# Layer 3 computed with edges on partitions, its bias folded into the last layer, window-row loads issued by ScalarE, more source-sorted blocks, and a reordered step schedule

A Trainium2 kernel in raw Bass, reviewed for correctness before it was run.

## The reference

~~~python
import numpy as np
import jax
import jax.numpy as jnp
def _softmax(x, axis=-1):
    return jax.nn.softmax(x, axis=axis)
def _gelu(x):
    return jax.nn.gelu(x, approximate=True)
def _silu(x):
    return jax.nn.silu(x)
def _sigmoid(x):
    return jax.nn.sigmoid(x)
def _layernorm(x, axis=-1, eps=1e-05):
    m = jnp.mean(x, axis=axis, keepdims=True)
    v = jnp.var(x, axis=axis, keepdims=True)
    return (x - m) / jnp.sqrt(v + eps)
def _scatter_add(tgt, idx, src, axis=0):
    return tgt.at[idx].add(src)
def _segment_sum(src, seg, n):
    return jax.ops.segment_sum(src, seg, n)
kernel_name = 'mk_gnn_resnorm_d1_gnn_r8_349c8b'
def setup_inputs(seed: int=0):
    np.random.seed(seed)
    _w = jnp.asarray
    def _rec_inputs():
        import jax
        import jax.numpy as jnp
        _gk = jax.random.key(seed)
        x = -0.0005121 + 1.001 * jax.random.normal(jax.random.fold_in(_gk, 1), (12500, 32), jnp.float32)
        src = jax.random.randint(jax.random.fold_in(_gk, 2), (200000,), 0, 12500, jnp.int32)
        dst = jax.random.randint(jax.random.fold_in(_gk, 3), (200000,), 0, 12500, jnp.int32)
        _o = jnp.argsort(dst, stable=True)
        src = src[_o]
        dst = dst[_o]
        edge_attr_4 = 0.000398945 + 1.00003 * jax.random.normal(jax.random.fold_in(_gk, 11), (200000, 4), jnp.float32)
        return (x, src, dst, edge_attr_4)
    x, src, dst, edge_attr_4 = _rec_inputs()
    def _L0_gnn_setup():
        import jax, jax.numpy as jnp
        import numpy as np
        N_NODES = 12500
        N_EDGES = 200000
        IN_DIM = 32
        HID = 64
        OUT_DIM = 32
        EDGE_DIM = 4
        key = jax.random.key(seed)
        ks = jax.random.split(key, 12)
        x = jax.random.normal(ks[0], (N_NODES, IN_DIM), dtype=jnp.float32)
        edge_index = jax.random.randint(ks[1], (2, N_EDGES), 0, N_NODES, dtype=jnp.int32)
        edge_attr = jax.random.normal(ks[2], (N_EDGES, EDGE_DIM), dtype=jnp.float32)
        def lin(k, fan_in, fan_out):
            kw, kb = jax.random.split(k)
            bound = 1.0 / np.sqrt(fan_in)
            W = jax.random.uniform(kw, (fan_in, fan_out), minval=-bound, maxval=bound, dtype=jnp.float32)
            b = jax.random.uniform(kb, (fan_out,), minval=-bound, maxval=bound, dtype=jnp.float32)
            return (W, b)
        W1, b1 = lin(ks[3], 2 * IN_DIM, HID)
        W2, b2 = lin(ks[4], HID, 2 * HID)
        W3, b3 = lin(ks[5], 2 * HID, HID)
        W4, b4 = lin(ks[6], HID, OUT_DIM)
        return {'x': x, 'edge_index': edge_index, 'edge_attr': edge_attr, 'W1': W1, 'b1': b1, 'W2': W2, 'b2': b2, 'W3': W3, 'b3': b3, 'W4': W4, 'b4': b4}
    _L0_gnn_all = _L0_gnn_setup()
    _L0_gnn_in = {k: v for k, v in _L0_gnn_all.items() if k in ('W1', 'b1', 'W2', 'b2', 'W3', 'b3', 'W4', 'b4')}
    del _L0_gnn_all
    return {'x': x, 'src': src, 'dst': dst, 'edge_attr_4': edge_attr_4, 'L0_gnn_W1': _L0_gnn_in['W1'], 'L0_gnn_b1': _L0_gnn_in['b1'], 'L0_gnn_W2': _L0_gnn_in['W2'], 'L0_gnn_b2': _L0_gnn_in['b2'], 'L0_gnn_W3': _L0_gnn_in['W3'], 'L0_gnn_b3': _L0_gnn_in['b3'], 'L0_gnn_W4': _L0_gnn_in['W4'], 'L0_gnn_b4': _L0_gnn_in['b4']}
def reference(x, src, dst, edge_attr_4, L0_gnn_W1, L0_gnn_b1, L0_gnn_W2, L0_gnn_b2, L0_gnn_W3, L0_gnn_b3, L0_gnn_W4, L0_gnn_b4):
    import jax
    import jax.numpy as jnp
    def _L0_gnn_ref(x, edge_index, edge_attr, W1, b1, W2, b2, W3, b3, W4, b4):
        import jax, jax.numpy as jnp
        import numpy as np
        N_NODES = 12500
        N_EDGES = 200000
        IN_DIM = 32
        HID = 64
        OUT_DIM = 32
        EDGE_DIM = 4
        j_idx = edge_index[0]
        i_idx = edge_index[1]
        x_j = x[j_idx]
        x_i = x[i_idx]
        msg = jnp.concatenate([x_i, x_j - x_i], axis=-1)
        h = jax.nn.relu(msg @ W1 + b1)
        h = jax.nn.relu(h @ W2 + b2)
        h = jax.nn.relu(h @ W3 + b3)
        m = h @ W4 + b4
        s = jax.ops.segment_sum(m, i_idx, num_segments=N_NODES)
        cnt = jax.ops.segment_sum(jnp.ones((m.shape[0],), m.dtype), i_idx, num_segments=N_NODES)
        return s / jnp.maximum(cnt, 1.0)[:, None]
    edge_index = jnp.stack([src, dst])
    x = _layernorm(x + _L0_gnn_ref(x, edge_index, edge_attr_4, L0_gnn_W1, L0_gnn_b1, L0_gnn_W2, L0_gnn_b2, L0_gnn_W3, L0_gnn_b3, L0_gnn_W4, L0_gnn_b4), axis=-1)
    return x
_drawn_inputs = setup_inputs
def setup_inputs(seed=0):
    import zlib
    import numpy as np
    out = dict(_drawn_inputs(seed))
    spreads = {}
    factors = {'L0_gnn_W1': 2.815, 'L0_gnn_b1': 8.0, 'L0_gnn_b2': 5.433, 'L0_gnn_b3': 2.688}
    for name, (base, spread) in spreads.items():
        noise = np.random.default_rng([zlib.crc32(name.encode()), seed]).standard_normal(out[name].shape)
        drawn = base * np.exp(spread * noise) if base else spread * noise
        out[name] = jnp.asarray(drawn.astype(out[name].dtype))
    for name, factor in factors.items():
        out[name] = (out[name] * factor).astype(out[name].dtype)
    return out
~~~

## The kernel before

This version passed the check below.

Parts that the change does not touch are left out, as marked.

~~~python
import concourse.bass as bass
from concourse import mybir
from contextlib import ExitStack
import math
F32 = mybir.dt.float32
BF16 = mybir.dt.bfloat16
I32 = mybir.dt.int32
I16 = mybir.dt.int16
ALU = mybir.AluOpType
ACT = mybir.ActivationFunctionType
AX = mybir.AxisListType
N, E = 12500, 200000
D, H1, H2, H3 = 32, 64, 128, 64
O = 32
P = 128
EPS = 1e-5
T = P
UT = 4
UE = UT * T
PT = 2 * UT
PE2 = PT * T
S_N = -(-E // PE2)
WIN = 84
KN = WIN // 2
K3 = 3 * KN
XP = 3 * D
SB = 52
HALVES = 64
GB = S_N - SB
B0 = SB * PE2
LP = GB // 2
LC = 2 * PE2
LT = LC // T
FULL = (E - B0) // T
HALF = E - B0 - FULL * T
GATHERS = FULL + 1
LAST = GATHERS - (GB - 1) * PT
TAILE = E - B0 - (GB - 1) * PE2
GT = GB * PT
SBL = -(-GT // T)
LISTS = 2 * SBL * T + 2 * LC
STEPS = []
AHEAD = 4
HALF_STEP, PARTS_STEP = 0, 1
FIRST_SORTED, LAST_SORTED = AHEAD + 3, S_N - 8
SORTED_AT = [FIRST_SORTED + k * (LAST_SORTED - FIRST_SORTED) // (SB - 1) for k in range(SB)]
# ... lines 47 to 51 left out
NB = -(-N // P)
SPREAD = 4.5
# ... lines 54 to 57 left out
WINDOWS = [(edge_of(P * a, -1), edge_of(P * a + P, 1)) for a in range(NB)]
CN, VCN = 8, 5
AT = [0]
for c, e in WINDOWS:
    AT.append(AT[-1] + e - c)
CHUNK = [round(NB * 0)]
# ... lines 64 to 66 left out
CW = [AT[CHUNK[n + 1]] - AT[CHUNK[n]] for n in range(CN)]
WC = max(CW)
QE, QN = 8, 5
PIECES = [(0, 1, 2), (3, 4, 5), (6, 7)]
LO = [min(a for a in range(NB) if WINDOWS[a][0] <= p < WINDOWS[a][1]) for p in range(PE2)]
HI = [max(a for a in range(NB) if WINDOWS[a][0] <= p < WINDOWS[a][1]) for p in range(PE2)]
assert all(WINDOWS[a][0] <= p < WINDOWS[a][1] for p in range(PE2) for a in range(LO[p], HI[p] + 1))
TURNS = NB
NROT = NB * P
LIFT = 1000.0
SHIFT = 14
NPAD = N + WIN
R = 10
RX = 3
PLAIN = 5
PB = 512 // LP
YC = 16
YG = 7
NP = 125
NC = N // NP
CH = 512 // O
CHUNKS = [(CH * n, CH) for n in range(NC // CH)] + [(NC - NC % CH, NC % CH)]
LAG = 2
XH = 2
XQ = 4
UP = 2 * UT // 2
BASES = SB + UP * LP
C_ID = 0
C_IOTA = C_ID + P
C_OFF = C_IOTA + KN + WIN
C_PID = C_OFF + 2
C_BLK = C_PID + 1
C_END = C_BLK + NB
def build(nc, x, src, dst, W1, b1, W2, b2, W3, b3, W4, b4, consts, bounds, out):
# ... lines 101 to 103 left out
    with ctx:
        def sb(name, shape, dt):
            return ctx.enter_context(nc.sbuf_tensor(name, shape, dt))
        def sem(name):
            return ctx.enter_context(nc.semaphore(name))
# ... lines 109 to 115 left out
        x_rows = nc.dram_tensor("x_rows", (2 * NROT, 3, D), BF16, kind="Internal").ap()
        z_rows = nc.dram_tensor("z_rows", (N, H1), F32, kind="Internal").ap()
        y_rows = nc.dram_tensor("y_rows", (NPAD, 3, H1), BF16, kind="Internal").ap()
        x_turned = nc.dram_tensor("x_turned", (NROT, 3, D), BF16, kind="Internal").ap()
        dst_rows = nc.dram_tensor("dst_rows", (SB * PE2 + LP * LC,), I16, kind="Internal").ap()
        src_rows = nc.dram_tensor("src_rows", (SB, AT[NB]), I16, kind="Internal").ap()
# ... lines 122 to 137 left out
        w3s = sb("w3s", [H2, H3], F32)
        w4s = sb("w4s", [H3 + 1, O], F32)
        w4mean = sb("w4mean", [H3 + 1, 1], F32)
        b1s = sb("b1s", [P, 1], F32)
        b2s = sb("b2s", [H2, 1], F32)
        b3s = sb("b3s", [P, 1], F32)
        ring_at = 4 * PT * WIN + 4 * PE2
        ring = ring_at // 2
        region = sb("region", [P, ring + max(2 * NC * D + 4 * PE2, (QE + QN) * WC // 2 + 1)], F32)
        region16 = region[:, :].bitcast(I16)
        onehot = part(region, 0, (2, PT, WIN))
        pick = part(region[:, :].bitcast(BF16), 4 * PT * WIN, (2, 2, PE2))[0:K3, :, :, :]
        rel16 = part(region16, 0, (LC,))[0:LP, :]
# ... lines 151 to 187 left out
        WORK = 6 * UE + UE * 2 + 2 * UE + 2 * PT * (H3 + 1)
        work = sb("work", [P, WORK], F32)
        h1 = part(work, 0, (2, UE))
        h2 = part(work, 2 * UE, (2, 2, UE))
        xcat = part(work, 6 * UE, (2, UE))
        x16 = part(work[:, :].bitcast(BF16), 12 * UE, (2, UE))
        h3 = part(work, 8 * UE, (2, UE))
        h3t = part(work, 10 * UE, (2, PT * (H3 + 1))).rearrange("p v (t h f) -> p v t h f", t=UT, h=2)
        z_new = [part(work, n * 5 * UE, (YC, H1))[0:NP, :, :] for n in range(2)]
        y_new = [part(work[:, :].bitcast(BF16), n * 10 * UE + 4 * UE, (YC, 3, H1))[0:NP, :, :, :] for n in range(2)]
        y_res = part(work, 10 * UE, (YC, H1))[0:NP, :, :]
        x_t = sb("x_t", [P, 2, 4, NP], F32)
        xj = sb("xj", [P, R, UT, 2, 2 * D], F32)
# ... lines 201 to 205 left out
        zq = part(region, 0, (NC, O))[0:NP, :, :]
        wide = part(xj.rearrange("p r t h f -> p (r t h f)"), 0, (2, CH // 4, NP))
        xmean = sb("xmean", [NP, NC], F32)
        eps = sb("eps", [NP, 1], F32)
        ps = ctx.enter_context(nc.psum_tensor("ps", [P, 8, 512], F32))
        XBANK = (0, 7)
        p_x, p_h1, p_h3 = ps[:, 0, :], ps[:, 1, :], ps[:, 4, :]
        p_h2 = ps[:, 2:4, :]
        p_ht = ps[:, 5, :]
        p_agg = ps[0:H3 + 1, 6, 0:WIN]
        p_xt = ps[:, 7, 0:4 * NP].rearrange("p (t n) -> p t n", t=4)
        p_zy = ps[0:NP, 3:7, :]
        p_base = ps[0:1, 2, 512 - BASES:512]
        p_few = ps[0:1, 7, 0:LP + 2 * SB]
        p_turns = ps[:, 7, 511:512]
# ... lines 221 to 258 left out
        s_masked, s_maskT, s_maskc = sem("sorted_dst_masked"), sem("sorted_dst_transposed"), sem("sorted_dst_copied")
        s_hot, s_block, s_unit0 = sem("source_onehots"), sem("chunks_selected"), sem("unit0_selected")
        s_turned = sem("rows_transposed")
        s_x2 = sem("x_in_once_more")
        s_l1 = [sem(f"layer1_unit{n}") for n in range(2)]
        s_l2 = [sem(f"layer2_unit{n}") for n in range(2)]
        s_l3, s_ht, s_agg = sem("layer3"), sem("layer3_turned"), sem("window_summed")
        s_h3a = sem("layer3_copied_by_scalar")
        s_pick, s_oh, s_h3c, s_acc = sem("pick_built"), sem("onehot_built"), sem("layer3_copied"), sem("sums_added")
        s_xc = [sem(f"x_copied_unit{n}") for n in range(2)]
        s_moved, s_centre = sem("windows_moved"), sem("centring_chain")
        s_r1, s_r3 = sem("relu1"), sem("relu3")
        s_r2 = [sem(f"relu2_unit{n}") for n in range(2)]
        s_tables = sem("tables_of_next_pass")
        s_arrive = sem("pass_arrived")
        per_pass = range(s_gath[0].num, s_arrive.num + 1)
        s_open = sem("pass_open")
        s_begun = sem("gathers_begun")
        s_strip = [sem(f"messages_in_strip{i}") for i in range(4)]
        s_wide, s_count = sem("messages_copied"), sem("counts_in")
        block = ctx.enter_context(nc.Block())
        def is_sorted(s):
            return STEPS[s] < SB
        def sorted_by(s):
            return sum(1 for n in range(s + 1) if is_sorted(n))
        GSTEP = [s for s in range(S_N) if not is_sorted(s)]
        SSTEP = [s for s in range(S_N) if is_sorted(s)]
        def gathers_of(g):
            return PT if g < GB - 1 else LAST
        def gathered_by(g):
            return 16 * sum(gathers_of(t) for t in range(g % R, g + 1, R))
        def base_at(s, h):
            n = STEPS[s]
            g = n - SB
# ... lines 293 to 305 left out
        def width(g):
            return min(YC, NC - g * YC)
        def rows_stored(eng, rows):
            for n in range(2):
                eng.wait_ge(rows[n], 2 * 16 * len(range(n, YG, 2)))
        def layer3_copied(eng, s):
            if s < AHEAD - 2:
                eng.wait_ge(s_h3a, s + 1)
            else:
                eng.wait_ge(s_h3c, s + 3 - AHEAD)
        def even_rows(n):
            return slice(0, n // 16 * 16), slice(n // 16 * 16, n)
        def piece(h):
            return slice(h * NC // XH, (h + 1) * NC // XH)
        def end_of_pass(eng, off):
            eng.sem_inc(s_arrive, 1)
            eng.wait_ge(s_open, off + WIN)
        @block.sync
        def _(sp):
# ... lines 325 to 328 left out
            sp.dma_start(src_i[0:FULL - fb * T, fb, :], tiled[fb * T:FULL, :]).then_inc(s_src, 16)
            sp.dma_start(src_i[FULL - fb * T:FULL - fb * T + 1, fb, 0:HALF], src[E - HALF:E].unsqueeze(0)).then_inc(s_src, 16)
            body = dst[B0:B0 + (LP - 1) * LC].rearrange("(p e) -> p e", e=LC)
            for rows in even_rows(LP - 1):
                sp.dma_start(dst_i[rows, :], body[rows, :]).then_inc(s_dst, 16)
            a = E - B0 - (LP - 1) * LC
            lastp = dst_i[LP - 1:LP, :]
            sp.dma_start(lastp[:, 0:a], dst[B0 + (LP - 1) * LC:E].unsqueeze(0)).then_inc(s_dst, 16)
            sp.dma_start(lastp[:, a:a + 2 * TAILE].rearrange("p (h e) -> p h e", e=TAILE),
                         dst[E - TAILE:E].unsqueeze(0).unsqueeze(0).to_broadcast([1, 2, TAILE])).then_inc(s_dst, 16)
            sp.dma_start(lastp[:, a + 2 * TAILE:LC], dst[E - HALF:E].unsqueeze(0)).then_inc(s_dst, 16)
            for v, t, full, done in ((dst, s_dst_i, True, s_sdst), (src, s_src_i, False, s_ssrc)):
                halves = v[0:HALVES * PE2].rearrange("(p h e) -> p h e", h=2, e=UE)
                for h in range(2):
                    rows = slice(h * HALVES, (h + 1) * HALVES)
                    sp.dma_start(t[rows, 0:UE], halves[:, h, :]).then_inc(done, 16)
                    if full:
                        sp.dma_start(t[rows, UE:PE2], halves[:, 1 - h, :]).then_inc(done, 16)
            sp.wait_ge(s_wz, 1)
            for h in range(2):
                r, c = 2 * D * h, H1 * h
                sp.dma_start(w1big[r:r + D, c:c + H1], W1[D:2 * D, :]).then_inc(s_w, 16)
                sp.dma_start(w2s[h * H1:(h + 1) * H1, :], W2).then_inc(s_w, 16)
                sp.dma_start(b1s[h * H1:(h + 1) * H1, :], b1.rearrange("(n a) -> n a", a=1)).then_inc(s_w, 16)
                sp.dma_start(b3s[h * H3:(h + 1) * H3, :], b3.rearrange("(n a) -> n a", a=1)).then_inc(s_w, 16)
            for k in range(3):
                sp.dma_start(w1par[k * D:(k + 1) * D, :], W1[D:2 * D, :]).then_inc(s_w, 16)
            sp.dma_start(w3s[:, :], W3).then_inc(s_w, 16)
            sp.dma_start(b2s[:, :], b2.rearrange("(n a) -> n a", a=1)).then_inc(s_w, 16)
            sp.wait_ge(s_w4z, 1)
            sp.dma_start(w4s[0:H3, 0:O], W4).then_inc(s_w, 16)
            sp.dma_start(w4s[H3:H3 + 1, 0:O], b4.rearrange("(a n) -> a n", a=1)).then_inc(s_w, 16)
            sp.wait_ge(s_set, 1)
            sp.dma_start(y_rows[N:NPAD, :, :].rearrange("n k f -> n (k f)"), zpad[:, :]).then_inc(s_ypad, 16)
            sp.dma_start(x_rows[N:NROT, :, :].rearrange("n k f -> n (k f)"), zpad[0:NROT - N, 0:XP]).then_inc(s_xst, 16)
            for g in range(YG):
# ... lines 365 to 370 left out
                for rows in even_rows(NP):
                    sp.dma_start(y_rows[0:N, :, :].rearrange("(p c) k f -> p c (k f)", p=NP)[rows, at, :],
                                 y_new[g % 2][rows, 0:w, :, :].rearrange("p c k f -> p c (k f)")).then_inc(s_yst[g % 2], 16)
                if g == 0:
                    sp.wait_ge(s_rel16, 1)
# ... lines 376 to 378 left out
                if g == 1:
                    sp.wait_ge(s_keys, 1)
                    for n, v in enumerate((bound_lo, bound_hi)):
                        sp.dma_start(v[0:SB, :], bounds[n, :].unsqueeze(0).to_broadcast([SB, PE2])).then_inc(s_bound, 16)
            def load_blocks(rows):
                sp.dma_start(xb, rows.rearrange("(a p) k f -> p a (k f)", p=P)).then_inc(s_xb, 16)
            sp.wait_ge(s_base, 1)
            def load_dst(s):
                u, n = s % RX, STEPS[s]
                if s >= RX:
                    sp.wait_ge(s_pick, s - RX + 1)
                if n == 0:
                    sp.wait_ge(s_sorted_st, 16)
                sp.dma_start(dstb[:, u, :], dst_rows[n * PE2:(n + 1) * PE2].unsqueeze(0).to_broadcast([K3, PE2]))\
                    .then_inc(s_dwin[u], 16)
            def load_rows(s):
                u = s % RX
                if s >= RX:
                    for h in range(2):
                        sp.wait_ge(s_l1[h], s - RX + 1)
                if is_sorted(s):
                    first = sp.value_load(base_i[0:1, base_at(s, 0):base_at(s, 0) + 1], min_val=0, max_val=N)
                    sp.dma_start(ywin[:, u, :, :], y_rows[bass.ds(first, WIN), :, :].rearrange(
                        "(k n) c f -> (n c) k f", k=2)).then_inc(s_ywin[u], 16)
                else:
                    for h in range(2):
                        first = sp.value_load(base_i[0:1, base_at(s, h):base_at(s, h) + 1], min_val=0, max_val=N)
                        sp.dma_start(ywin[:, u, h, :], y_rows[bass.ds(first, KN), :, :].rearrange("n c f -> (n c) f"))\
                            .then_inc(s_ywin[u], 16)
            def store_windows(c):
                if c < VCN:
                    sp.wait_ge(s_stage_v, c + 1)
                else:
                    sp.wait_ge(s_stage, c - VCN + 1)
                a, b = AT[CHUNK[c]], AT[CHUNK[c + 1]]
                sp.dma_start(src_rows[:, a:b], stage[0:SB, a:b]).then_inc(s_stage_st, 16)
            def load_windows(b, c):
# ... lines 416 to 420 left out
                    sp.wait_ge(s_hot, q - QE + 1)
                sp.dma_start(spread[:, q % QE, 0:CW[c]], src_rows[b:b + 1, AT[CHUNK[c]]:AT[CHUNK[c + 1]]]
                             .to_broadcast([P, CW[c]])).then_inc(s_spread[q % QE], 16)
            def load_first():
                for s in range(RX):
                    load_dst(s)
                    load_rows(s)
            def step(s):
                for lead in range(3):
                    if s + lead < S_N and is_sorted(s + lead) and STEPS[s + lead] + 1 < SB:
                        for c in PIECES[2 - lead]:
                            load_windows(STEPS[s + lead] + 1, c)
                if s + RX < S_N:
                    load_dst(s + RX)
                    load_rows(s + RX)
                if s == AHEAD:
                    for c in range(CN):
                        store_windows(c)
                    for c in range(CN):
                        load_windows(0, c)
                if s == SSTEP[-1] + 1:
                    sp.wait_ge(s_block, CN * SB)
                    for rows in even_rows(NP):
                        sp.dma_start(x_nat[rows, :], x.rearrange("(p c) f -> p (c f)", p=NP)[rows, :]).then_inc(s_x2, 16)
            sp.wait_ge(s_dst_st, 2 * 16)
            sp.wait_ge(s_ypad, 16)
            rows_stored(sp, s_yst)
            load_first()
            for s in range(AHEAD):
                if s == AHEAD - 1:
                    sp.wait_ge(s_cast, 1)
                    sp.dma_start(dst_rows[0:B0].rearrange("(p e) -> p e", e=PE2), rel16s[:, :]).then_inc(s_sorted_st, 16)
                step(s)
                if s == HALF_STEP:
                    sp.wait_ge(s_half, 1)
                    sp.dma_start(key0[0:SB, 0:UE], key0[HALVES:HALVES + SB, UE:PE2]).then_inc(s_across, 16)
                if s == PARTS_STEP:
                    for h in range(XH):
# ... lines 459 to 548 left out
        def _(act):
# ... lines 550 to 577 left out
            def split_more(g):
                act.wait_ge(s_yres, g + 1)
                nc.scalar.activation(y_new[g % 2][:, 0:width(g), 1, :], y_res[:, 0:width(g), :], ACT.Copy).then_inc(s_ymid, 1)
            def copy_turned(g):
                act.wait_ge(s_xt, g + 1)
                if g >= 2:
                    for i in range(4):
                        act.wait_ge(s_zy4[i], g - 1)
                nc.scalar.activation(x_t[:, g % 2, 0:width(g) // 4, :], p_xt[:, 0:width(g) // 4, :], ACT.Copy).then_inc(s_xtc, 1)
            copy_turned(0)
            for g in range(YG):
                if g + 1 < YG:
                    copy_turned(g + 1)
                split_rows(g)
                if g == 0:
                    act.wait_ge(s_rel, 1)
                    nc.scalar.activation(rel16, rel_f, ACT.Copy).then_inc(s_rel16, 1)
                split_more(g)
            act.wait_ge(s_w, 15 * 16)
            act.wait_ge(s_set, 2)
            def window_sources(c):
                for a in range(CHUNK[c], CHUNK[c + 1]):
                    c0, c1 = WINDOWS[a]
                    done = nc.scalar.activation(stage[0:SB, AT[a]:AT[a + 1]], src16[:, c0:c1], ACT.Identity,
                                                bias=blk[0:SB, a:a + 1])
                done.then_inc(s_stage, 1)
            def copy_x(s):
                act.wait_ge(s_unit0, sorted_by(s))
                if s >= 1:
                    act.wait_ge(s_l1[0], s)
                nc.scalar.activation(x16[0:XP, 0, :], ps[0:XP, XBANK[0], :], ACT.Copy).then_inc(s_xc[0], 1)
            def copy_plain(s):
                act.wait_ge(s_turned, gathered_in(s))
                if s >= 1:
                    for h in range(2):
                        act.wait_ge(s_l1[h], s)
                nc.scalar.activation(xcat[:, 0, :], p_x, ACT.Copy).then_inc(s_xc[0], 1)
            def relu1(s):
                v = s % 2
                if not is_sorted(s):
                    act.wait_ge(s_turned, gathered_in(s))
                for h in range(2):
                    act.wait_ge(s_l1[h], s + 1)
                if s >= 2:
                    act.wait_ge(s_l2[0], s - 1)
                    act.wait_ge(s_l2[1], s - 1)
                nc.scalar.activation(h1[:, v, :], p_h1, ACT.Relu, bias=b1s[:, 0:1]).then_inc(s_r1, 1)
            def relu2(s):
                v = s % 2
                for h in range(2):
                    act.wait_ge(s_l2[h], s + 1)
                    if s >= 2:
                        act.wait_ge(s_l3, 2 * (s - 1))
                    nc.scalar.activation(h2[:, v, h, :], p_h2[:, h, :], ACT.Relu, bias=b2s[:, 0:1]).then_inc(s_r2[h], 1)
            def relu3(s):
                v = s % 2
                act.wait_ge(s_l3, 2 * (s + 1))
                if s >= 2:
                    act.wait_ge(s_ht, s - 1)
                nc.scalar.activation(h3[:, v, :], p_h3, ACT.Relu, bias=b3s[:, 0:1]).then_inc(s_r3, 1)
            def copy_layer3(s):
                act.wait_ge(s_ht, s + 1)
                if s >= 2:
                    act.wait_ge(s_agg, s - 1)
                nc.scalar.activation(h3t[:, s % 2, :, :, 0:H3], p_ht.rearrange("p (t h f) -> p t h f", t=UT, h=2), ACT.Copy)\
                    .then_inc(s_h3a, 1)
            def step(s):
                if s < S_N and is_plain(s):
                    copy_plain(s)
                if s >= 1:
                    relu2(s - 1)
                if s < S_N and is_sorted(s):
                    copy_x(s)
                if s < S_N:
                    relu1(s)
                if 2 <= s < AHEAD:
                    copy_layer3(s - 2)
                if s >= 1:
                    relu3(s - 1)
            for s in range(AHEAD):
                step(s)
                if s == 0:
                    act.wait_ge(s_lists, 1)
                    nc.scalar.activation(sums[:, 0:LISTS], zero[0:H3 + 1, 0:1].to_broadcast([H3 + 1, LISTS]),
                                         ACT.Copy).then_inc(s_sum0, 1)
                if s == 0:
                    for h in range(XH):
                        nc.scalar.activation(x_parts[0:NP, piece(h), 0, :], xv[:, piece(h), :], ACT.Copy).then_inc(s_hi, 1)
                if s == 1:
                    for h in range(XH):
                        act.wait_ge(s_res, h + 1)
                        nc.scalar.activation(x_parts[0:NP, piece(h), 1, :], rv[:, piece(h), :], ACT.Copy).then_inc(s_mid, 1)
                if s == AHEAD - 1:
                    act.wait_ge(s_rowi, 1)
                    nc.scalar.activation(rel16s[:, :], key1[0:SB, :].bitcast(I32), ACT.Copy).then_inc(s_cast, 1)
                    act.wait_ge(s_srci, 1)
                    nc.scalar.activation(src16[:, :], scr0.bitcast(I32), ACT.Copy).then_inc(s_cast, 1)
            act.wait_ge(s_end, 1)
            end = act.value_load(passes_end[0:1, 0:1], min_val=1, max_val=2 * TURNS * NPAD)
            with act.Fori(0, end, WIN) as off:
# ... lines 678 to 680 left out
                    window_sources(c)
                for s in range(AHEAD, S_N + 1):
                    step(s)
                with act.If(off + WIN < end):
                    end_of_pass(act, off)
                    act.sem_inc(s_begun, 1)
                    for s in range(AHEAD):
                        step(s)
            def root(n):
                c0, w = CHUNKS[n]
                act.wait_ge(s_var, n + 1)
                nc.scalar.activation(std[:, c0:c0 + w], var[:, c0:c0 + w], ACT.Sqrt, bias=eps[:, 0:1],
                                     scale=1.0 / O).then_inc(s_std, 1)
# ... lines 694 to 715 left out
        def _(pe):
# ... lines 717 to 850 left out
            def selected_layer1(s):
                free_layer1(s)
                for h in range(2):
                    pe.wait_ge(s_xc[h], copies_by(s) if h == 0 else sorted_by(s))
                for k in range(3):
                    for h in range(2):
# ... lines 857 to 859 left out
            def layer2(s):
                pe.wait_ge(s_r1, s + 1)
                for h in range(2):
                    if s >= 1:
                        pe.wait_ge(s_r2[h], s)
                    r = h * H1
                    nc.tensor.matmul(p_h2[:, h, :], w2s[r:r + H1, :], h1[r:r + H1, s % 2, :],
                                     start=True, stop=True).then_inc(s_l2[h], 1)
            def layer3(s):
                if s >= 1:
                    pe.wait_ge(s_r3, s)
                for h in range(2):
                    pe.wait_ge(s_r2[h], s + 1)
                    nc.tensor.matmul(p_h3[h * H3:(h + 1) * H3, :], w3s[:, :], h2[:, s % 2, h, :],
                                     start=True, stop=True).then_inc(s_l3, 1)
            def turn_layer3(s):
                pe.wait_ge(s_r3, s + 1)
                if s >= 1:
                    layer3_copied(pe, s - 1)
                for t in range(UT):
                    turned = nc.tensor.transpose(p_ht[:, t * T:(t + 1) * T], h3[:, s % 2, t * T:(t + 1) * T], ident)
                turned.then_inc(s_ht, 1)
            def sum_window(s):
                v = s % 2
                layer3_copied(pe, s)
                pe.wait_ge(s_oh, s + 1)
                if s >= 1:
                    pe.wait_ge(s_acc, added_by(s - 1))
                for j in range(PT):
# ... lines 889 to 892 left out
                    else:
                        summed = nc.tensor.matmul(p_agg[:, h * KN:(h + 1) * KN], h3t[:, v, t, h, :], onehot[:, v, j, 0:KN],
                                                  start=t == 0, stop=t == UT - 1)
                summed.then_inc(s_agg, 1)
            def stay_busy(n):
                for k in range(n):
                    nc.tensor.matmul(ps[0:XP, 0, :], xb[:, 0, :], x_p[:, 0:512], start=True, stop=True)
            def step(s):
                if s < S_N:
                    if is_sorted(s):
                        selected_x(s, 2)
                    elif is_plain(s):
                        plain_x(s)
                    else:
                        gathered_x(s)
                stay_busy({S_N + 1: 3}.get(s, 0))
                if 2 <= s <= S_N + 1:
                    turn_layer3(s - 2)
                stay_busy({S_N: 4, S_N + 1: 2, S_N + 2: 8}.get(s, 0))
                if s >= 3:
                    sum_window(s - 3)
                for lead in (1, 2):
                    if s >= AHEAD and s + lead < S_N and is_sorted(s + lead):
                        selected_x(s + lead, 2 - lead)
                if s < S_N and is_sorted(s):
                    selected_layer1(s)
                if 1 <= s <= S_N:
                    layer3(s - 1)
                if s < S_N:
                    layer2(s)
            for s in range(AHEAD):
                step(s)
            pe.wait_ge(s_widep, 2)
            pe.wait_ge(s_missp, 1)
            nc.tensor.transpose(p_few[:, 0:LP], wide_g[:, :], ident[0:LP, 0:LP])
            nc.tensor.transpose(p_few[:, LP:LP + SB], wide_s[0:SB, :], ident[0:SB, 0:SB])
            nc.tensor.transpose(p_few[:, LP + SB:LP + 2 * SB], miss_s[:, :], ident[0:SB, 0:SB]).then_inc(s_fewT, 1)
            pe.wait_ge(s_turns, 1)
            nc.tensor.matmul(p_turns, ones[:, :], few[0:1, 3:4], start=True, stop=True).then_inc(s_turnsT, 1)
            pe.wait_ge(s_end, 1)
            end = pe.value_load(passes_end[0:1, 0:1], min_val=1, max_val=2 * TURNS * NPAD)
            with pe.Fori(0, end, WIN) as off:
                turn_masked()
                for s in range(AHEAD, S_N + 3):
                    step(s)
                with pe.If(off + WIN < end):
                    end_of_pass(pe, off)
                    pe.sem_inc(s_begun, 1)
                    for s in range(AHEAD):
                        step(s)
            by_node = sums[:, 0:N].rearrange("f (p c) -> f p c", c=NC)
            def messages(n):
# ... lines 945 to 947 left out
                for i in range(4):
                    at = c0 + i * (w // 4)
                    nc.tensor.matmul(ps[i * O:(i + 1) * O, n % 2, 0:w // 4 * NP], w4s[:, :], by_node[:, :, at:at + w // 4],
                                     start=True, stop=True).then_inc(s_strip[i], 1)
            def turn_messages(n):
                pe.wait_ge(s_wide, n + 1)
# ... lines 954 to 969 left out
        def _(dve):
# ... lines 971 to 1026 left out
                        dst_rel[:, SB * PT:S_N * PT].rearrange("e (p b) -> e b p", b=LT)[:, k * PB:k * PB + n, :],
                        ps[:, k, 0:n * LP].rearrange("e (b p) -> e b p", p=LP))
                link(placed)
                nc.vector.memset(dst_rel[HALF:P, SB * PT + GATHERS - 1:SB * PT + GATHERS], -1.0)
                nc.vector.memset(dst_rel[:, SB * PT + GATHERS:S_N * PT], -1.0)
            def weights():
                dve.wait_ge(s_w, 15 * 16)
                w = w1par[0:XP, :]
                link(nc.vector.tensor_copy(w1p[0:XP, 0, :], w))
                link(nc.vector.tensor_tensor(w, w, w1p[0:XP, 0, :], ALU.subtract))
                link(nc.vector.tensor_copy(w1p[0:XP, 1, :], w))
                nc.vector.tensor_tensor(w1p[0:XP, 2, :], w, w1p[0:XP, 1, :], ALU.subtract)
                link(nc.vector.tensor_reduce(w4mean[:, :], w4s[:, 0:O], AX.X, ALU.add))
                link(nc.vector.tensor_scalar(w4mean[:, :], w4mean[:, :], -1.0 / O, None, ALU.mult))
                nc.vector.tensor_scalar(w4s[:, 0:O], w4s[:, 0:O], w4mean[:, 0:1], None, ALU.add).then_inc(s_ready, 1)
            def subtract_part0(h):
                dve.wait_ge(s_hi, h + 1)
                nc.vector.tensor_tensor(rv[:, piece(h), :], xv[:, piece(h), :], x_parts[0:NP, piece(h), 0, :],
                                        ALU.subtract).then_inc(s_res, 1)
            def subtract_part1(h):
                dve.wait_ge(s_mid, h + 1)
                nc.vector.tensor_tensor(x_parts[0:NP, piece(h), 2, :], rv[:, piece(h), :], x_parts[0:NP, piece(h), 1, :],
                                        ALU.subtract).then_inc(s_lo, 1)
            def decode():
                key, rel_i, src_i32 = key0[0:SB, :].bitcast(I32), key1[0:SB, :].bitcast(I32), scr0.bitcast(I32)
                block, lo, hi = scr1, bound_lo[0:SB, :], bound_hi[0:SB, :]
                dve.wait_ge(s_lo, XH)
                nc.vector.tensor_scalar(rel_i, key, (1 << SHIFT) - 1, None, ALU.bitwise_and).then_inc(s_rowi, 1)
                nc.vector.tensor_scalar(src_i32, key, SHIFT, (1 << SHIFT) - 1, ALU.logical_shift_right, ALU.bitwise_and)\
                    .then_inc(s_srci, 1)
# ... lines 1057 to 1134 left out
            BESIDE = [(0, 0)] + [(5 * g, 5 * g + 5) for g in range(YG - 2)] + [(5 * (YG - 2), 5 * (YG - 2) + 8)]
            FIRST = [(BESIDE[-1][1], across), (across, len(merges))]
# ... lines 1137 to 1204 left out
            def copy_x(s):
                if s >= 1:
                    for h in range(2):
                        dve.wait_ge(s_l1[h], s)
                dve.wait_ge(s_block, CN * sorted_by(s))
                nc.vector.tensor_copy(x16[0:XP, 1, :], ps[0:XP, XBANK[1], :]).then_inc(s_xc[1], 1)
            def copy_layer3(s):
                dve.wait_ge(s_ht, s + 1)
                if s >= 2:
                    dve.wait_ge(s_agg, s - 1)
                nc.vector.tensor_copy(h3t[:, s % 2, :, :, 0:H3], p_ht.rearrange("p (t h f) -> p t h f", t=UT, h=2))\
                    .then_inc(s_h3c, 1)
            def build_onehot(s):
                v, n = s % 2, STEPS[s]
                if s >= 2:
                    dve.wait_ge(s_agg, s - 1)
                if n == 0:
                    dve.wait_ge(s_maskc, 1)
# ... lines 1223 to 1233 left out
                last.then_inc(s_oh, 1)
            def add_sums(s):
                dve.wait_ge(s_agg, s + 1)
                w = WIN if is_sorted(s) else KN
                for h in range(1 if is_sorted(s) else 2):
# ... lines 1239 to 1241 left out
                    else:
                        dve.wait_ge(s_acc, added_by(s - 1) + h if s else h)
                    first = dve.value_load(base_i[0:1, base_at(s, h):base_at(s, h) + 1], min_val=0, max_val=N)
                    win = sums[:, bass.ds(first, w)]
                    nc.vector.tensor_tensor(win, win, p_agg[:, h * KN:h * KN + w], ALU.add).then_inc(s_acc, 1)
            def centre_x(q):
                cs = slice(q * NC // XQ, (q + 1) * NC // XQ)
                link_pass(nc.vector.tensor_reduce(xmean[:, cs], xc[:, cs, :], AX.X, ALU.add))
                link_pass(nc.vector.tensor_scalar(xmean[:, cs], xmean[:, cs], 1.0 / D, None, ALU.mult))
                link_pass(nc.vector.tensor_tensor(xc[:, cs, :], xc[:, cs, :],
                                                  xmean[:, cs].unsqueeze(2).to_broadcast([NP, NC // XQ, D]), ALU.subtract))
            def step(s):
                if s < S_N and is_sorted(s):
                    copy_x(s)
                if AHEAD <= s <= S_N + 1:
                    copy_layer3(s - 2)
                if s + 1 < S_N:
                    build_pick(s + 1)
                if 2 <= s <= S_N + 1:
                    build_onehot(s - 2)
                if s >= 3:
                    add_sums(s - 3)
                for lead in (1, 2, 3):
                    if s >= AHEAD and s + lead < S_N and is_sorted(s + lead):
                        for c in PIECES[3 - lead]:
                            build_hot(STEPS[s + lead], c)
            build_pick(0)
            for s in range(AHEAD):
# ... lines 1270 to 1276 left out
                if s == 1:
                    for h in range(XH):
                        subtract_part1(h)
                if s == AHEAD - 2:
                    decode()
            count_passes()
            dve.wait_ge(s_end, 1)
            end = dve.value_load(passes_end[0:1, 0:1], min_val=1, max_val=2 * TURNS * NPAD)
            with dve.Fori(0, end, WIN) as off:
                dve.wait_ge(s_cast, 2)
                dve.wait_ge(s_decoded, 1)
                mask_sorted()
                for c in range(VCN):
# ... lines 1290 to 1344 left out
_INS = ['x', 'src', 'dst', 'L0_gnn_W1', 'L0_gnn_b1', 'L0_gnn_W2', 'L0_gnn_b2', 'L0_gnn_W3', 'L0_gnn_b3', 'L0_gnn_W4',
        'L0_gnn_b4']
def kernel(**inputs):
# ... lines 1348 to 1353 left out
    for name in _INS:
        a = _np.ascontiguousarray(inputs[name])
        arrays[f"in_{name}"] = a
        args.append(nc.dram_tensor(f"in_{name}", a.shape, _mybir.dt.from_np(a.dtype), kind="ExternalInput").ap())
# ... lines 1358 to 1365 left out
    for name, v in (("in_consts", c), ("in_bounds", _np.array([LO, HI], _np.float32))):
        arrays[name] = v
        args.append(nc.dram_tensor(name, v.shape, _mybir.dt.from_np(v.dtype), kind="ExternalInput").ap())
    args.append(nc.dram_tensor("out_0", (N, O), F32, kind="ExternalOutput").ap())
# ... lines 1370 to 1373 left out
~~~

## The change

Layer 3 now uses the layer-2 activations as the stationary operand, so its output lands with edges on partitions and the PE transpose, the ScalarE relu and one copy all disappear. The relu becomes `max(x, -b3)` on VectorE while PSUM is evacuated. The missing `+b3` is carried through W4 into the bias row, which the count column of the window sums multiplies. The loads of `ywin` move from the sync queue to the ScalarE queue, window summing moves one step earlier, and `SB` rises from 52 to 60 so that fewer edges are gathered.

~~~diff
--- before.py
+++ after.py
@@ -23,9 +23,9 @@
 WIN = 84
 KN = WIN // 2
 K3 = 3 * KN
 XP = 3 * D
-SB = 52
+SB = 60
 HALVES = 64
 GB = S_N - SB
 B0 = SB * PE2
 LP = GB // 2
@@ -140,8 +140,9 @@
         w4mean = sb("w4mean", [H3 + 1, 1], F32)
         b1s = sb("b1s", [P, 1], F32)
         b2s = sb("b2s", [H2, 1], F32)
         b3s = sb("b3s", [P, 1], F32)
+        floor3 = sb("floor3", [P, H3], F32)
         ring_at = 4 * PT * WIN + 4 * PE2
         ring = ring_at // 2
         region = sb("region", [P, ring + max(2 * NC * D + 4 * PE2, (QE + QN) * WC // 2 + 1)], F32)
         region16 = region[:, :].bitcast(I16)
@@ -190,9 +191,8 @@
         h1 = part(work, 0, (2, UE))
         h2 = part(work, 2 * UE, (2, 2, UE))
         xcat = part(work, 6 * UE, (2, UE))
         x16 = part(work[:, :].bitcast(BF16), 12 * UE, (2, UE))
-        h3 = part(work, 8 * UE, (2, UE))
         h3t = part(work, 10 * UE, (2, PT * (H3 + 1))).rearrange("p v (t h f) -> p v t h f", t=UT, h=2)
         z_new = [part(work, n * 5 * UE, (YC, H1))[0:NP, :, :] for n in range(2)]
         y_new = [part(work[:, :].bitcast(BF16), n * 10 * UE + 4 * UE, (YC, 3, H1))[0:NP, :, :, :] for n in range(2)]
         y_res = part(work, 10 * UE, (YC, H1))[0:NP, :, :]
@@ -208,11 +208,12 @@
         xmean = sb("xmean", [NP, NC], F32)
         eps = sb("eps", [NP, 1], F32)
         ps = ctx.enter_context(nc.psum_tensor("ps", [P, 8, 512], F32))
         XBANK = (0, 7)
-        p_x, p_h1, p_h3 = ps[:, 0, :], ps[:, 1, :], ps[:, 4, :]
+        p_x, p_h1 = ps[:, 0, :], ps[:, 1, :]
         p_h2 = ps[:, 2:4, :]
-        p_ht = ps[:, 5, :]
+        p_h3 = ps[:, 4:6, :].rearrange("p v (t h f) -> p v t h f", t=UT, h=2)
+        p_b4 = ps[H3:H3 + 1, 7, 256:256 + O]
         p_agg = ps[0:H3 + 1, 6, 0:WIN]
         p_xt = ps[:, 7, 0:4 * NP].rearrange("p (t n) -> p t n", t=4)
         p_zy = ps[0:NP, 3:7, :]
         p_base = ps[0:1, 2, 512 - BASES:512]
@@ -261,19 +262,19 @@
         s_turned = sem("rows_transposed")
         s_x2 = sem("x_in_once_more")
         s_l1 = [sem(f"layer1_unit{n}") for n in range(2)]
         s_l2 = [sem(f"layer2_unit{n}") for n in range(2)]
-        s_l3, s_ht, s_agg = sem("layer3"), sem("layer3_turned"), sem("window_summed")
-        s_h3a = sem("layer3_copied_by_scalar")
+        s_l3, s_agg = sem("layer3"), sem("window_summed")
         s_pick, s_oh, s_h3c, s_acc = sem("pick_built"), sem("onehot_built"), sem("layer3_copied"), sem("sums_added")
         s_xc = [sem(f"x_copied_unit{n}") for n in range(2)]
         s_moved, s_centre = sem("windows_moved"), sem("centring_chain")
-        s_r1, s_r3 = sem("relu1"), sem("relu3")
+        s_r1 = sem("relu1")
         s_r2 = [sem(f"relu2_unit{n}") for n in range(2)]
         s_tables = sem("tables_of_next_pass")
         s_arrive = sem("pass_arrived")
         per_pass = range(s_gath[0].num, s_arrive.num + 1)
         s_open = sem("pass_open")
+        s_b4 = sem("bias_through_w4")
         s_begun = sem("gathers_begun")
         s_strip = [sem(f"messages_in_strip{i}") for i in range(4)]
         s_wide, s_count = sem("messages_copied"), sem("counts_in")
         block = ctx.enter_context(nc.Block())
@@ -308,12 +309,9 @@
         def rows_stored(eng, rows):
             for n in range(2):
                 eng.wait_ge(rows[n], 2 * 16 * len(range(n, YG, 2)))
         def layer3_copied(eng, s):
-            if s < AHEAD - 2:
-                eng.wait_ge(s_h3a, s + 1)
-            else:
-                eng.wait_ge(s_h3c, s + 3 - AHEAD)
+            eng.wait_ge(s_h3c, s + 1)
         def even_rows(n):
             return slice(0, n // 16 * 16), slice(n // 16 * 16, n)
         def piece(h):
             return slice(h * NC // XH, (h + 1) * NC // XH)
@@ -353,8 +351,9 @@
                 sp.dma_start(b3s[h * H3:(h + 1) * H3, :], b3.rearrange("(n a) -> n a", a=1)).then_inc(s_w, 16)
             for k in range(3):
                 sp.dma_start(w1par[k * D:(k + 1) * D, :], W1[D:2 * D, :]).then_inc(s_w, 16)
             sp.dma_start(w3s[:, :], W3).then_inc(s_w, 16)
+            sp.dma_start(floor3[:, :], b3.unsqueeze(0).to_broadcast([P, H3])).then_inc(s_w, 16)
             sp.dma_start(b2s[:, :], b2.rearrange("(n a) -> n a", a=1)).then_inc(s_w, 16)
             sp.wait_ge(s_w4z, 1)
             sp.dma_start(w4s[0:H3, 0:O], W4).then_inc(s_w, 16)
             sp.dma_start(w4s[H3:H3 + 1, 0:O], b4.rearrange("(a n) -> a n", a=1)).then_inc(s_w, 16)
@@ -390,22 +389,8 @@
                 if n == 0:
                     sp.wait_ge(s_sorted_st, 16)
                 sp.dma_start(dstb[:, u, :], dst_rows[n * PE2:(n + 1) * PE2].unsqueeze(0).to_broadcast([K3, PE2]))\
                     .then_inc(s_dwin[u], 16)
-            def load_rows(s):
-                u = s % RX
-                if s >= RX:
-                    for h in range(2):
-                        sp.wait_ge(s_l1[h], s - RX + 1)
-                if is_sorted(s):
-                    first = sp.value_load(base_i[0:1, base_at(s, 0):base_at(s, 0) + 1], min_val=0, max_val=N)
-                    sp.dma_start(ywin[:, u, :, :], y_rows[bass.ds(first, WIN), :, :].rearrange(
-                        "(k n) c f -> (n c) k f", k=2)).then_inc(s_ywin[u], 16)
-                else:
-                    for h in range(2):
-                        first = sp.value_load(base_i[0:1, base_at(s, h):base_at(s, h) + 1], min_val=0, max_val=N)
-                        sp.dma_start(ywin[:, u, h, :], y_rows[bass.ds(first, KN), :, :].rearrange("n c f -> (n c) f"))\
-                            .then_inc(s_ywin[u], 16)
             def store_windows(c):
                 if c < VCN:
                     sp.wait_ge(s_stage_v, c + 1)
                 else:
@@ -423,17 +408,15 @@
                              .to_broadcast([P, CW[c]])).then_inc(s_spread[q % QE], 16)
             def load_first():
                 for s in range(RX):
                     load_dst(s)
-                    load_rows(s)
             def step(s):
                 for lead in range(3):
                     if s + lead < S_N and is_sorted(s + lead) and STEPS[s + lead] + 1 < SB:
                         for c in PIECES[2 - lead]:
                             load_windows(STEPS[s + lead] + 1, c)
                 if s + RX < S_N:
                     load_dst(s + RX)
-                    load_rows(s + RX)
                 if s == AHEAD:
                     for c in range(CN):
                         store_windows(c)
                     for c in range(CN):
@@ -442,10 +425,8 @@
                     sp.wait_ge(s_block, CN * SB)
                     for rows in even_rows(NP):
                         sp.dma_start(x_nat[rows, :], x.rearrange("(p c) f -> p (c f)", p=NP)[rows, :]).then_inc(s_x2, 16)
             sp.wait_ge(s_dst_st, 2 * 16)
-            sp.wait_ge(s_ypad, 16)
-            rows_stored(sp, s_yst)
             load_first()
             for s in range(AHEAD):
                 if s == AHEAD - 1:
                     sp.wait_ge(s_cast, 1)
@@ -592,10 +573,31 @@
                 if g == 0:
                     act.wait_ge(s_rel, 1)
                     nc.scalar.activation(rel16, rel_f, ACT.Copy).then_inc(s_rel16, 1)
                 split_more(g)
-            act.wait_ge(s_w, 15 * 16)
+            act.wait_ge(s_w, 16 * 16)
             act.wait_ge(s_set, 2)
+            def load_rows(s):
+                u = s % RX
+                if s >= RX:
+                    for h in range(2):
+                        act.wait_ge(s_l1[h], s - RX + 1)
+                if is_sorted(s):
+                    first = act.value_load(base_i[0:1, base_at(s, 0):base_at(s, 0) + 1], min_val=0, max_val=N)
+                    act.dma_start(ywin[:, u, :, :], y_rows[bass.ds(first, WIN), :, :].rearrange(
+                        "(k n) c f -> (n c) k f", k=2)).then_inc(s_ywin[u], 16)
+                else:
+                    for h in range(2):
+                        first = act.value_load(base_i[0:1, base_at(s, h):base_at(s, h) + 1], min_val=0, max_val=N)
+                        act.dma_start(ywin[:, u, h, :], y_rows[bass.ds(first, KN), :, :].rearrange("n c f -> (n c) f"))\
+                            .then_inc(s_ywin[u], 16)
+            def load_first_rows():
+                for s in range(RX):
+                    load_rows(s)
+            act.wait_ge(s_base, 1)
+            act.wait_ge(s_ypad, 16)
+            rows_stored(act, s_yst)
+            load_first_rows()
             def window_sources(c):
                 for a in range(CHUNK[c], CHUNK[c + 1]):
                     c0, c1 = WINDOWS[a]
                     done = nc.scalar.activation(stage[0:SB, AT[a]:AT[a + 1]], src16[:, c0:c1], ACT.Identity,
@@ -626,22 +628,10 @@
                 v = s % 2
                 for h in range(2):
                     act.wait_ge(s_l2[h], s + 1)
                     if s >= 2:
-                        act.wait_ge(s_l3, 2 * (s - 1))
+                        act.wait_ge(s_l3, s - 1)
                     nc.scalar.activation(h2[:, v, h, :], p_h2[:, h, :], ACT.Relu, bias=b2s[:, 0:1]).then_inc(s_r2[h], 1)
-            def relu3(s):
-                v = s % 2
-                act.wait_ge(s_l3, 2 * (s + 1))
-                if s >= 2:
-                    act.wait_ge(s_ht, s - 1)
-                nc.scalar.activation(h3[:, v, :], p_h3, ACT.Relu, bias=b3s[:, 0:1]).then_inc(s_r3, 1)
-            def copy_layer3(s):
-                act.wait_ge(s_ht, s + 1)
-                if s >= 2:
-                    act.wait_ge(s_agg, s - 1)
-                nc.scalar.activation(h3t[:, s % 2, :, :, 0:H3], p_ht.rearrange("p (t h f) -> p t h f", t=UT, h=2), ACT.Copy)\
-                    .then_inc(s_h3a, 1)
             def step(s):
                 if s < S_N and is_plain(s):
                     copy_plain(s)
                 if s >= 1:
@@ -649,12 +639,10 @@
                 if s < S_N and is_sorted(s):
                     copy_x(s)
                 if s < S_N:
                     relu1(s)
-                if 2 <= s < AHEAD:
-                    copy_layer3(s - 2)
-                if s >= 1:
-                    relu3(s - 1)
+                if s + RX < S_N:
+                    load_rows(s + RX)
             for s in range(AHEAD):
                 step(s)
                 if s == 0:
                     act.wait_ge(s_lists, 1)
@@ -683,8 +671,10 @@
                     step(s)
                 with act.If(off + WIN < end):
                     end_of_pass(act, off)
                     act.sem_inc(s_begun, 1)
+                    act.wait_ge(s_tables, 1)
+                    load_first_rows()
                     for s in range(AHEAD):
                         step(s)
             def root(n):
                 c0, w = CHUNKS[n]
@@ -865,21 +855,16 @@
                     r = h * H1
                     nc.tensor.matmul(p_h2[:, h, :], w2s[r:r + H1, :], h1[r:r + H1, s % 2, :],
                                      start=True, stop=True).then_inc(s_l2[h], 1)
             def layer3(s):
-                if s >= 1:
-                    pe.wait_ge(s_r3, s)
+                if s >= 2:
+                    layer3_copied(pe, s - 2)
                 for h in range(2):
                     pe.wait_ge(s_r2[h], s + 1)
-                    nc.tensor.matmul(p_h3[h * H3:(h + 1) * H3, :], w3s[:, :], h2[:, s % 2, h, :],
-                                     start=True, stop=True).then_inc(s_l3, 1)
-            def turn_layer3(s):
-                pe.wait_ge(s_r3, s + 1)
-                if s >= 1:
-                    layer3_copied(pe, s - 1)
-                for t in range(UT):
-                    turned = nc.tensor.transpose(p_ht[:, t * T:(t + 1) * T], h3[:, s % 2, t * T:(t + 1) * T], ident)
-                turned.then_inc(s_ht, 1)
+                    for t in range(UT):
+                        made = nc.tensor.matmul(p_h3[:, s % 2, t, h, :], h2[:, s % 2, h, t * T:(t + 1) * T], w3s[:, :],
+                                                start=True, stop=True)
+                made.then_inc(s_l3, 1)
             def sum_window(s):
                 v = s % 2
                 layer3_copied(pe, s)
                 pe.wait_ge(s_oh, s + 1)
@@ -904,14 +889,11 @@
                     elif is_plain(s):
                         plain_x(s)
                     else:
                         gathered_x(s)
-                stay_busy({S_N + 1: 3}.get(s, 0))
-                if 2 <= s <= S_N + 1:
-                    turn_layer3(s - 2)
-                stay_busy({S_N: 4, S_N + 1: 2, S_N + 2: 8}.get(s, 0))
-                if s >= 3:
-                    sum_window(s - 3)
+                stay_busy({S_N: 4, S_N + 1: 6}.get(s, 0))
+                if s >= 2:
+                    sum_window(s - 2)
                 for lead in (1, 2):
                     if s >= AHEAD and s + lead < S_N and is_sorted(s + lead):
                         selected_x(s + lead, 2 - lead)
                 if s < S_N and is_sorted(s):
@@ -921,8 +903,10 @@
                 if s < S_N:
                     layer2(s)
             for s in range(AHEAD):
                 step(s)
+            pe.wait_ge(s_w, 16 * 16)
+            nc.tensor.matmul(p_b4, b3s[0:H3, :], w4s[0:H3, :], start=True, stop=True).then_inc(s_b4, 1)
             pe.wait_ge(s_widep, 2)
             pe.wait_ge(s_missp, 1)
             nc.tensor.transpose(p_few[:, 0:LP], wide_g[:, :], ident[0:LP, 0:LP])
             nc.tensor.transpose(p_few[:, LP:LP + SB], wide_s[0:SB, :], ident[0:SB, 0:SB])
@@ -932,9 +916,9 @@
             pe.wait_ge(s_end, 1)
             end = pe.value_load(passes_end[0:1, 0:1], min_val=1, max_val=2 * TURNS * NPAD)
             with pe.Fori(0, end, WIN) as off:
                 turn_masked()
-                for s in range(AHEAD, S_N + 3):
+                for s in range(AHEAD, S_N + 2):
                     step(s)
                 with pe.If(off + WIN < end):
                     end_of_pass(pe, off)
                     pe.sem_inc(s_begun, 1)
@@ -1029,17 +1013,21 @@
                 link(placed)
                 nc.vector.memset(dst_rel[HALF:P, SB * PT + GATHERS - 1:SB * PT + GATHERS], -1.0)
                 nc.vector.memset(dst_rel[:, SB * PT + GATHERS:S_N * PT], -1.0)
             def weights():
-                dve.wait_ge(s_w, 15 * 16)
+                dve.wait_ge(s_w, 16 * 16)
                 w = w1par[0:XP, :]
                 link(nc.vector.tensor_copy(w1p[0:XP, 0, :], w))
                 link(nc.vector.tensor_tensor(w, w, w1p[0:XP, 0, :], ALU.subtract))
                 link(nc.vector.tensor_copy(w1p[0:XP, 1, :], w))
                 nc.vector.tensor_tensor(w1p[0:XP, 2, :], w, w1p[0:XP, 1, :], ALU.subtract)
+                nc.vector.tensor_scalar(floor3[:, :], floor3[:, :], -1.0, None, ALU.mult).then_inc(s_ready, 1)
+            def last_weights():
+                dve.wait_ge(s_b4, 1)
+                link(nc.vector.tensor_tensor(w4s[H3:H3 + 1, :], w4s[H3:H3 + 1, :], p_b4, ALU.add))
                 link(nc.vector.tensor_reduce(w4mean[:, :], w4s[:, 0:O], AX.X, ALU.add))
                 link(nc.vector.tensor_scalar(w4mean[:, :], w4mean[:, :], -1.0 / O, None, ALU.mult))
-                nc.vector.tensor_scalar(w4s[:, 0:O], w4s[:, 0:O], w4mean[:, 0:1], None, ALU.add).then_inc(s_ready, 1)
+                link(nc.vector.tensor_scalar(w4s[:, 0:O], w4s[:, 0:O], w4mean[:, 0:1], None, ALU.add))
             def subtract_part0(h):
                 dve.wait_ge(s_hi, h + 1)
                 nc.vector.tensor_tensor(rv[:, piece(h), :], xv[:, piece(h), :], x_parts[0:NP, piece(h), 0, :],
                                         ALU.subtract).then_inc(s_res, 1)
@@ -1208,12 +1196,15 @@
                         dve.wait_ge(s_l1[h], s)
                 dve.wait_ge(s_block, CN * sorted_by(s))
                 nc.vector.tensor_copy(x16[0:XP, 1, :], ps[0:XP, XBANK[1], :]).then_inc(s_xc[1], 1)
             def copy_layer3(s):
-                dve.wait_ge(s_ht, s + 1)
+                dve.wait_ge(s_l3, s + 1)
                 if s >= 2:
                     dve.wait_ge(s_agg, s - 1)
-                nc.vector.tensor_copy(h3t[:, s % 2, :, :, 0:H3], p_ht.rearrange("p (t h f) -> p t h f", t=UT, h=2))\
+                if s == 0:
+                    dve.wait_ge(s_ready, 1)
+                nc.vector.tensor_tensor(h3t[:, s % 2, :, :, 0:H3], p_h3[:, s % 2, :, :, :],
+                                        floor3[:, :].unsqueeze(1).unsqueeze(1).to_broadcast([P, UT, 2, H3]), ALU.max)\
                     .then_inc(s_h3c, 1)
             def build_onehot(s):
                 v, n = s % 2, STEPS[s]
                 if s >= 2:
@@ -1250,18 +1241,18 @@
                 link_pass(nc.vector.tensor_scalar(xmean[:, cs], xmean[:, cs], 1.0 / D, None, ALU.mult))
                 link_pass(nc.vector.tensor_tensor(xc[:, cs, :], xc[:, cs, :],
                                                   xmean[:, cs].unsqueeze(2).to_broadcast([NP, NC // XQ, D]), ALU.subtract))
             def step(s):
+                if 2 <= s <= S_N + 1:
+                    copy_layer3(s - 2)
+                if s >= 3:
+                    add_sums(s - 3)
                 if s < S_N and is_sorted(s):
                     copy_x(s)
-                if AHEAD <= s <= S_N + 1:
-                    copy_layer3(s - 2)
                 if s + 1 < S_N:
                     build_pick(s + 1)
-                if 2 <= s <= S_N + 1:
-                    build_onehot(s - 2)
-                if s >= 3:
-                    add_sums(s - 3)
+                if 1 <= s <= S_N:
+                    build_onehot(s - 1)
                 for lead in (1, 2, 3):
                     if s >= AHEAD and s + lead < S_N and is_sorted(s + lead):
                         for c in PIECES[3 - lead]:
                             build_hot(STEPS[s + lead], c)
@@ -1279,8 +1270,9 @@
                         subtract_part1(h)
                 if s == AHEAD - 2:
                     decode()
             count_passes()
+            last_weights()
             dve.wait_ge(s_end, 1)
             end = dve.value_load(passes_end[0:1, 0:1], min_val=1, max_val=2 * TURNS * NPAD)
             with dve.Fori(0, end, WIN) as off:
                 dve.wait_ge(s_cast, 2)
~~~

## The check

The check is the build for the chip, then a run in the instruction-level simulator with its race detector on. The run must end, and the outputs must be finite and agree with the reference within bounds. The ways it can end:

A. it passes
B. a data race: two accesses to the same memory (SBUF, PSUM or DRAM) that nothing orders, a PSUM bank conflict among them
C. a semaphore race: a wait that different increments can meet, or an increment or clear that is not ordered with a wait and can change what the wait sees
D. deadlock or hang: instructions wait on each other for ever, whether the build finds the cycle, the simulator stops, or the run times out
E. NaN or inf turns up in an output or on the way
F. wrong values: finite, but they differ from the reference by more than the check allows
G. a read of memory that was never written or still holds another tile's data, or an access out of bounds
H. the build refuses the kernel: no space, an operand or instruction that the hardware rules do not allow, or a check of the builder such as low-precision accumulation
I. the chip stops the program with an error

## The review, before the run

**Algebra and layout.** `relu(x+b3) = max(x,-b3)+b3`, so the summed message gains `cnt * (b3 @ W4)`. `p_b4` is `b3s[0:H3].T @ w4s[0:H3]`, taken before centring. `last_weights` adds it to row `H3`, then reduces and centres, which is the right order. `h3t[e,t,h,f]` keeps its meaning, because the stationary slice `h2[:, v, h, t*T:(t+1)*T]` gives edge `e` of block `t`. The output is [128,64], and eight of them fill one bank exactly.

**PSUM banks 4 and 5.** `p_h3` alternates by `s % 2`.
- `layer3(s)` waits for `s_h3c >= s-1`, so the copy of `s-2` has finished reading that bank.
- VectorE's copy of `s-1` reads the bank that `layer3(s)` does not write.
- Each matmul is a closed group. The PSUM page of the Trainium skill says a start clears bits and not data, so eight starts in one bank are harmless.

**PSUM bank 7.** `p_b4` sits at partition 64, columns 256 to 287. `p_few` is partition 0, columns 0 to 187 (68+120), and `p_turns` is column 511.
- PE writes b4, then few, then turns.
- VectorE should read turns in `count_passes` and then b4. The next PE use, `turn_masked`, should wait for a mask that VectorE makes after `last_weights`.
- No sorted step touches bank 7 earlier: the first is step 7, and its lead work begins at step 5.

**Counts.**
- `s_w`: 8+3+1+1+1+2 = 16 DMAs, and every visible wait is `16 * 16`.
- `s_l3`: one increment per step. `relu2(s)` waits for `s-1` and `copy_layer3(s)` for `s+1`.
- `s_h3c`: now has a single producer for all steps, and `layer3_copied` is plainly `s+1`.
- `s_b4` is created after `s_arrive`, so it lies outside `per_pass` and is not cleared.

**Deadlock trace at step s.**
- PE `sum_window(s-2)` needs copy `s-2` (first thing in VectorE step s), onehot `s-2` (VectorE step s-1) and `add_sums(s-3)` (VectorE step s).
- That `add_sums` needs `sum_window(s-3)`, from PE step s-1.
- `copy_x(s)` needs `selected_x(s, 2)`, which PE issues before `sum_window`.
- Last steps: PE ends at S_N+1 with window S_N-1, matching the last `copy_layer3` and `add_sums`.
- `build_hot` with a ring of 5 still finds its slots freed by the lead calls. The sorted spacing is 3 or 4, as it was before.

**Row loads on ScalarE.** They wait on `s_base`, `s_ypad` and both `s_yst`. Reuse of `ywin[u]` waits on `s_l1`, which `relu1(s)` has already met. Rows 0 to 2 come from `load_first_rows`, and step s loads s+3, so each row loads once. The next-pass branch waits on `s_tables`.

**Waits dropped from sync.** `load_first` no longer follows the y stores, so the `dstb` loads can run beside them. The y stores read `y_new`, which ends at 10*UE. The VectorE writes made early go to `pick`, `onehot` and `h3t` (from 10*UE), so nothing overlaps. `rel16` overlaps `onehot`, but the `s_dst_st` wait stays ahead of `load_first`. ScalarE, which does reuse that area, waits for the stores itself.

**Earlier onehot.** `build_onehot(0)` now precedes the last merges. `region` reserves `4 * PE2` beyond `ring`, the size of four sort buffers, so they should not meet `onehot`.

**SB = 60.** GB=136, LP=68, BASES=332, GATHERS=1083, LAST=3, HALF=64, TAILE=320. SB fits HALVES=64, `SB*PT`=480 fits a bank, and 7*68=476 fits too. In bank 2, placed data reach column 136 and `p_base` starts at 180.

**Operands.** The max takes one PSUM and one SBUF input. This meets the PSUM page's limit of one PSUM tensor input per VectorE instruction. `floor3` is fully loaded, and its negation is covered by `s_ready`. The b4 output starts at partition 64, a legal column tile.

**Numerics.** fp32 throughout, and b3 is about 0.24 at most, so cancellation is tiny.

**Least trust.** Unseen code: the bank `turn_masked` uses, that `weights()` runs before VectorE step 2, where `zpad` lies now that only ScalarE waits on `s_ypad`, and the SBUF room for `floor3`. An x_rows store already reads `zpad` with its own semaphore, which suggests `zpad` is not overlaid by `pick`. Removing `p_ht` without other edits suggests `turn_masked` did not use it.

Chances: A 72%, B 9%, C 3%, D 5%, E 1%, F 4%, G 2%, H 3%, I 1%.

Forecast: A

## The result

The version passed the check. It also gave the right result on a Trainium2 chip.

## Why

The run ended with right values, the race detector raised nothing, and the chip agreed. No other run is printed, so every slip below is not run.

**Layer 3 in two banks.** `p_h3` puts step `s` in bank 4 or 5 by `s % 2`. PE refills a bank only after `if s >= 2: layer3_copied(pe, s - 2)`, which is `s_h3c >= s - 1`. VectorE's copy of `s - 2` has then left that bank. The wait is already met when PE reaches it, because `sum_window(s - 1)`, earlier in the same PE step, waits for `s_h3c >= s`. The eight `start=True` matmuls per bank are each complete, and the PSUM page of the Trainium skill says a start clears status bits and leaves data.

**Increments of `s_l3`.** There is now one per step, and `relu2(s)` waits for `s - 1`. Had `2 * (s - 1)` stayed, `relu2(3)` would wait for 4, which is `layer3(3)`. In ScalarE's order that wait stands before the activations that raise `s_r2` to 4, and `layer3(3)` waits for those. Neither could go on.

**End of the pass.** `S_N` is 196. PE's last step is 197, which calls `sum_window(195)`, and VectorE's last `copy_layer3` is also 195. With `S_N + 3` kept, step 198 would call `sum_window(196)`, but a pass makes only 196 copies.

**Window sums one step earlier.** `sum_window(s - 2)` needs `build_onehot(s - 2)` from VectorE step `s - 1`, and `copy_layer3(s - 2)` and `add_sums(s - 3)` from VectorE step `s`. Of PE, the printed lines of that `add_sums` ask for nothing later than step `s - 1`. `copy_x(s)` needs `selected_x(s, 2)`, which PE issues before the window sum. No cycle closes.

**Rows loaded by ScalarE.** `load_rows(s + RX)` waits for `s_l1 >= s + 1`, and stands after `relu1(s)`, which has made the same wait. At the head of a sorted step it would come before `copy_x(s)`, whose `s_xc[0]` increment `selected_layer1(s)` waits for. ScalarE would then wait for PE, and PE for a later ScalarE instruction. The waits on `s_ypad` and the y stores moved along with the loads; ScalarE also waits on `s_base`, and sync keeps its own wait on it.

**The folded bias.** `max(x, -b3)` differs from `relu(x + b3)` by exactly `b3` in real arithmetic. The count column multiplies row `H3`, so adding `b3 @ W4` there restores it once per edge. `last_weights` adds before it takes the mean. Added after centring, the term would carry an uncentred mean into the output.

**Readiness of weights.** Sixteen DMAs now raise `s_w`, and all three waits shown say `16 * 16`. `s_ready` now follows the negated `floor3`, and no longer the centred `w4s`. The final `w4s` write is passed to `link` instead. It precedes the whole VectorE loop, and so every `s_acc` increment of that loop. The message matmuls come after PE's loop, which waits on those increments.

**Sizes at `SB = 60`.** `LP` is 68 and `BASES` 332, so `p_base` starts at column 180. Sorted steps stay 3 or 4 apart.

**Not settled.** The bodies of `turn_masked`, `count_passes` and `link`, and the place where `weights()` is called, are left out. Nothing printed says whether a second pass ran, so the branch with `act.wait_ge(s_tables, 1)` may be untried.

## On a chip

A simulator pass does not by itself show that PSUM accesses stay apart under real timing; the Trainium skill's PSUM page says two engines on one bank and quadrant at the same time raise an error and can return wrong data. Here the chip run gave the right result, though nothing shown says how often it was run or whether the second-pass branch was taken.

## The review in hindsight

The forecast was right. What decided it was counting each changed semaphore against its waits and tracing step `s` across PE and VectorE: "matching the last `copy_layer3` and `add_sums`" closed the likeliest hang, and the `s_h3c >= s-1` count closed the likeliest bank conflict, which the wait in `sum_window(s - 1)` excludes as well.

There is one real gap. The review confirmed that `floor3` is covered by `s_ready`, but did not follow the value that `s_ready` used to cover. The centred `w4s` lost that increment in the diff, and its readers in `messages` are in another engine's code. The order can now come through `link` and the later `s_acc` increments. That step could have been worked out from the printed lines, apart from the body of `link`. The "Least trust" paragraph listed left-out code and did not name this moved signal.

## What to carry to other kernels

When a stage moves to another engine or another step, recount its semaphore from zero: the number of increments per step, every wait that scales with it, and the last trip of each engine's loop. When a wait moves to another queue, check that no instruction it depends on stands later in that same queue. When an increment moves to a different instruction, list everything it used to cover and find what orders each of those now.
